# Token statistics phase: the layer-norm scaling moves from the Vector engine to GpSimd, and the Vector engine keeps only the statistics

A Trainium2 kernel in raw Bass, reviewed for correctness before it was run.

## The reference

~~~python
import numpy as np
import jax
import jax.numpy as jnp
def _softmax(x, axis=-1):
    return jax.nn.softmax(x, axis=axis)
def _gelu(x):
    return jax.nn.gelu(x, approximate=True)
def _silu(x):
    return jax.nn.silu(x)
def _sigmoid(x):
    return jax.nn.sigmoid(x)
def _layernorm(x, axis=-1, eps=1e-05):
    m = jnp.mean(x, axis=axis, keepdims=True)
    v = jnp.var(x, axis=axis, keepdims=True)
    return (x - m) / jnp.sqrt(v + eps)
def _scatter_add(tgt, idx, src, axis=0):
    return tgt.at[idx].add(src)
def _segment_sum(src, seg, n):
    return jax.ops.segment_sum(src, seg, n)
kernel_name = 'mk_macaron_d1_jaxref_r8_e040f0'
def setup_inputs(seed: int=0):
    np.random.seed(seed)
    _w = jnp.asarray
    def _L0_attn_setup():
        import jax, jax.numpy as jnp
        from jax import lax
        import numpy as np
        DIM = 128
        HEADS = 16
        B, N = (2, 256)
        def sn_dense(x, W, u, sigma_param):
            v = lax.stop_gradient(W @ u)
            v = lax.stop_gradient(v / jnp.linalg.norm(v, ord=2))
            u2 = lax.stop_gradient(W.T @ v)
            u2 = lax.stop_gradient(u2 / jnp.linalg.norm(u2, ord=2))
            sigma = jnp.einsum('c,cd,d->', v, W, u2)
            return x @ (sigma_param[0] / sigma * W)
        key = jax.random.key(seed)
        ks = jax.random.split(key, 5)
        std = 0.1
        batch = jax.random.normal(ks[0], (B, N, DIM), dtype=jnp.float32)
        W_qkv = jax.random.normal(ks[1], (DIM, 3 * DIM), dtype=jnp.float32) * std
        W_proj = jax.random.normal(ks[2], (DIM, DIM), dtype=jnp.float32) * std
        u_qkv = jax.random.normal(ks[3], (3 * DIM,), dtype=jnp.float32)
        u_qkv = u_qkv / jnp.linalg.norm(u_qkv)
        u_proj = jax.random.normal(ks[4], (DIM,), dtype=jnp.float32)
        u_proj = u_proj / jnp.linalg.norm(u_proj)
        sigma_qkv = jnp.ones((1,), dtype=jnp.float32)
        sigma_proj = jnp.ones((1,), dtype=jnp.float32)
        return {'batch': batch, 'W_qkv': W_qkv, 'u_qkv': u_qkv, 'sigma_qkv': sigma_qkv, 'W_proj': W_proj, 'u_proj': u_proj, 'sigma_proj': sigma_proj}
    _L0_attn_in = _L0_attn_setup()
    def _L0_ffn_setup():
        import jax, jax.numpy as jnp
        import numpy as np
        B, S, D, E, F = (4, 256, 128, 8, 512)
        MIN_CAPACITY = 4
        def _make_waff():
            g = D // E
            scale = E / D
            w = np.zeros((E, D), np.float32)
            for i in range(E):
                w[i, i * g:(i + 1) * g] = scale
            return jnp.asarray(w)
        key = jax.random.key(seed)
        ks = jax.random.split(key, 6)
        inputs = jax.random.normal(ks[0], (B, S, D), dtype=jnp.float32)
        W1 = jax.random.normal(ks[1], (E, D, F), dtype=jnp.float32) * (1.0 / np.sqrt(D))
        b1 = jnp.zeros((E, F), dtype=jnp.float32)
        W2 = jax.random.normal(ks[2], (E, F, D), dtype=jnp.float32) * (1.0 / np.sqrt(F))
        b2 = jnp.zeros((E, D), dtype=jnp.float32)
        return {'inputs': inputs, 'waff': _make_waff(), 'W1': W1, 'b1': b1, 'W2': W2, 'b2': b2, 'affinity_threshold': jnp.float32(0.5)}
    _L0_ffn_in = _L0_ffn_setup()
    _d = {'L0_attn_batch': _L0_attn_in['batch'], 'L0_attn_W_qkv': _L0_attn_in['W_qkv'], 'L0_attn_u_qkv': _L0_attn_in['u_qkv'], 'L0_attn_sigma_qkv': _L0_attn_in['sigma_qkv'], 'L0_attn_W_proj': _L0_attn_in['W_proj'], 'L0_attn_u_proj': _L0_attn_in['u_proj'], 'L0_attn_sigma_proj': _L0_attn_in['sigma_proj'], 'L0_ffn_waff': _L0_ffn_in['waff'], 'L0_ffn_W1': _L0_ffn_in['W1'], 'L0_ffn_b1': _L0_ffn_in['b1'], 'L0_ffn_W2': _L0_ffn_in['W2'], 'L0_ffn_b2': _L0_ffn_in['b2'], 'L0_ffn_affinity_threshold': _L0_ffn_in['affinity_threshold']}
    _x0 = _d['L0_attn_batch']
    _d['L0_attn_batch'] = jax.random.normal(jax.random.fold_in(jax.random.key(seed), 1), (32, 256, 128), dtype=_x0.dtype)
    del _x0
    return _d
def reference(L0_attn_batch, L0_attn_W_qkv, L0_attn_u_qkv, L0_attn_sigma_qkv, L0_attn_W_proj, L0_attn_u_proj, L0_attn_sigma_proj, L0_ffn_waff, L0_ffn_W1, L0_ffn_b1, L0_ffn_W2, L0_ffn_b2, L0_ffn_affinity_threshold):
    def _L0_attn_ref(batch, W_qkv, u_qkv, sigma_qkv, W_proj, u_proj, sigma_proj):
        import jax, jax.numpy as jnp
        from jax import lax
        import numpy as np
        DIM = 128
        HEADS = 16
        B, N = (2, 256)
        def sn_dense(x, W, u, sigma_param):
            v = lax.stop_gradient(W @ u)
            v = lax.stop_gradient(v / jnp.linalg.norm(v, ord=2))
            u2 = lax.stop_gradient(W.T @ v)
            u2 = lax.stop_gradient(u2 / jnp.linalg.norm(u2, ord=2))
            sigma = jnp.einsum('c,cd,d->', v, W, u2)
            return x @ (sigma_param[0] / sigma * W)
        b, n, d = batch.shape
        h = HEADS
        hd = d // h
        qkv = sn_dense(batch, W_qkv, u_qkv, sigma_qkv)
        q, k, v = jnp.split(qkv, 3, axis=-1)
        split_heads = lambda t: t.reshape(b, n, h, hd).transpose(0, 2, 1, 3)
        q, k, v = (split_heads(q), split_heads(k), split_heads(v))
        scale = hd ** (-0.5)
        att = jnp.einsum('bhqd,bhkd->bhqk', q, k) * scale
        causal = jnp.tril(jnp.ones((n, n), dtype=jnp.float32))
        big_neg = jnp.finfo(att.dtype).min
        att = jnp.where(causal[None, None] == 0, big_neg, att)
        att = jax.nn.softmax(att, axis=-1)
        x = jnp.einsum('bhqk,bhkd->bhqd', att, v)
        x = x.transpose(0, 2, 1, 3).reshape(b, n, d)
        x = sn_dense(x, W_proj, u_proj, sigma_proj)
        return x
    def _L0_ffn_ref(inputs, waff, W1, b1, W2, b2, affinity_threshold):
        import jax, jax.numpy as jnp
        import numpy as np
        B, S, D, E, F = (4, 256, 128, 8, 512)
        MIN_CAPACITY = 4
        def _make_waff():
            g = D // E
            scale = E / D
            w = np.zeros((E, D), np.float32)
            for i in range(E):
                w[i, i * g:(i + 1) * g] = scale
            return jnp.asarray(w)
        num = jnp.einsum('bsd,ed->bse', inputs, waff)
        x_norm = jnp.linalg.norm(inputs, axis=-1, keepdims=True)
        w_norm = jnp.linalg.norm(waff, axis=-1)
        aff = num / (x_norm * w_norm[None, None, :] + 1e-09)
        router_probs = jax.nn.softmax(aff, axis=-1)
        cap = jnp.floor(S * jax.nn.sigmoid(aff.mean() - affinity_threshold)).astype(jnp.int32)
        cap = jnp.minimum(jnp.maximum(cap, MIN_CAPACITY), S)
        tcr = jax.nn.one_hot(jnp.argmax(router_probs, axis=-1), E, dtype=inputs.dtype)
        order = jnp.argsort(-aff, axis=1)
        ranks = jnp.argsort(order, axis=1)
        ecr = (ranks < cap).astype(inputs.dtype)
        dispatch = tcr * ecr
        masks = jnp.moveaxis(dispatch, -1, 0)
        def body(acc, expert):
            W1e, b1e, W2e, b2e, me = expert
            xi = inputs * me[..., None]
            h = jax.nn.gelu(xi @ W1e + b1e, approximate=False)
            return (acc + (h @ W2e + b2e), None)
        out, _ = jax.lax.scan(body, jnp.zeros_like(inputs), (W1, b1, W2, b2, masks))
        return out
    x = L0_attn_batch
    x = x + 0.5 * _L0_ffn_ref(_layernorm(x, axis=-1), L0_ffn_waff, L0_ffn_W1, L0_ffn_b1, L0_ffn_W2, L0_ffn_b2, L0_ffn_affinity_threshold)
    x = x + _L0_attn_ref(_layernorm(x, axis=-1), L0_attn_W_qkv, L0_attn_u_qkv, L0_attn_sigma_qkv, L0_attn_W_proj, L0_attn_u_proj, L0_attn_sigma_proj)
    x = x + 0.5 * _L0_ffn_ref(_layernorm(x, axis=-1), L0_ffn_waff, L0_ffn_W1, L0_ffn_b1, L0_ffn_W2, L0_ffn_b2, L0_ffn_affinity_threshold)
    return x
_drawn_inputs = setup_inputs
def setup_inputs(seed=0):
    import zlib
    import numpy as np
    out = dict(_drawn_inputs(seed))
    spreads = {'L0_ffn_b1': (0.0, 0.1), 'L0_ffn_b2': (0.0, 0.1)}
    factors = {}
    for name, (base, spread) in spreads.items():
        noise = np.random.default_rng([zlib.crc32(name.encode()), seed]).standard_normal(out[name].shape)
        drawn = base * np.exp(spread * noise) if base else spread * noise
        out[name] = jnp.asarray(drawn.astype(out[name].dtype))
    for name, factor in factors.items():
        out[name] = (out[name] * factor).astype(out[name].dtype)
    return out
~~~

## The kernel before

This version passed the check below.

Parts that the change does not touch are left out, as marked.

~~~python
import numpy as np
import concourse.bass as bass
from concourse import mybir
from contextlib import ExitStack
F32 = mybir.dt.float32
BF16 = mybir.dt.bfloat16
I32 = mybir.dt.int32
ALU = mybir.AluOpType
ACT = mybir.ActivationFunctionType
AX = mybir.AxisListType
P = 128
D = 128
E, F = 8, 512
FC = F // P
B, S = 32, 256
TPB = S // P
T = B * S
NT = T // P
G = E + 1
NS = NT + G - 1
U = 8
BANK = 512
NSX = NS + U
XW = D + 4
H, HD = 16, 8
HP = H // 2
NQ = 4
ROWS = 96
MAGIC = 1.5 * 2 ** 23
LN_EPS = 1e-5
TIE = -1e-37
def ds(start, n):
    return bass.ds(start, n)
class Mem:
# ... lines 35 to 37 left out
    def clear(self):
        if self.sems:
            for n in range(min(self.sems), max(self.sems) + 1):
                if n in self.sems and n - 1 not in self.sems:
                    end = n
                    while end in self.sems:
# ... lines 44 to 46 left out
    def sb(self, name, shape, dt=F32):
        return self.ctx.enter_context(self.nc.sbuf_tensor(name, shape, dt))
    def ps(self, name, shape, dt=F32):
        size = int(np.prod(shape[1:]))
        whole = self.ctx.enter_context(self.nc.psum_tensor(name, [P, -(-size // BANK) * BANK], dt))
        out = whole[:, 0:size]
        return out if len(shape) == 2 else out.rearrange("p (a b) -> p a b", a=shape[1])
    def sem(self, name):
        sem = self.ctx.enter_context(self.nc.semaphore(name))
# ... lines 56 to 64 left out
def preamble(nc, m, io, c):
    ctx = ExitStack()
    with ctx:
# ... lines 68 to 100 left out
        N_SMALL = 10
# ... lines 102 to 185 left out
            pe.wait_ge(ask, 2)
            nc.tensor.matmul(pm[4][:, 0:2], c.ones[:, :], col[:, 2:4], start=True, stop=True).then_inc(told, 1)
            pe.wait_ge(ask, 3)
            for w in range(2):
                last = nc.tensor.matmul(pm[5][:, parts[w]], v_bc[w][:, :], w_raw[:, parts[w]], start=True, stop=True)
            last.then_inc(told, 1)
            pe.wait_ge(ask, 4)
            nc.tensor.matmul(pm[4][:, 0:2], c.ones[:, :], col[:, 2:4], start=True, stop=True).then_inc(told, 1)
            pe.wait_ge(b1_g, 1)
            pe.wait_ge(w_ffn, 32)
            for n in range(E * FC):
                last = nc.tensor.matmul(pm[2][0:E, 0:D], gelu_b1[:, n * E:(n + 1) * E], c.w2[:, n // FC, n % FC, :],
                                        start=(n == 0), stop=(n == E * FC - 1))
            last.then_inc(k_done, 1)
            pe.wait_ge(ask, 5)
            nc.tensor.matmul(pm[3][0:G, 0:D], c.ones[0:E, 0:G], b2_rows[:, :], start=True, stop=True).then_inc(told, 1)
        @blk.vector
        def _(dve):
            v = nc.vector
            s = Steps(dve, vstep)
            dve.wait_ge(picked, 2)
            v.tensor_reduce(sel[:, :], pick[:, :, :], axis=AX.X, op=ALU.add).then_inc(selected, 1)
            for k in range(NQ):
                v.memset(c.kb[k][0:ROWS, :, :, :].bitcast(F32), 0.0).then_inc(minus, 1)
                v.memset(c.qs[k][ROWS:P, :, :].bitcast(F32), 0.0).then_inc(minus, 1)
            v.memset(gelu_b1[:, :], 0.0).then_inc(filled, 1)
            v.memset(c.b1t[:, E, :], 0.0).then_inc(filled, 1)
            v.memset(c.cst[:, :, :], 0.0).then_inc(filled, 1)
            dve.wait_ge(ints, 4)
            for dst, src in ((c.iota[:, :], iota_i[:, :]), (c.part[:, :], part_i[:, :]),
                             (c.tile1[:, :], tile_i[:, :]), (c.down[:, :], down_i[:, :])):
                s.step(v.tensor_copy(dst, src))
            dve.wait_ge(w_in, 16 * N_SMALL)
            dve.wait_ge(small_t, 1)
            s.step(v.tensor_copy(c.waff_t[:, :], pm[1][:, 0:E]))
            v.tensor_tensor(sq[:, :], c.waff_t[:, :], c.waff_t[:, :], ALU.mult).then_inc(ask, 1)
            dve.wait_ge(told, 1)
            v.tensor_copy(sq[:, :], pm[1][:, 16:16 + E]).then_inc(powask, 1)
            dve.wait_ge(pows, 1)
            dve.wait_ge(early, 5)
            s.step(v.tensor_tensor(prod[:, :], w_raw[:, :], u_row[:, :], ALU.mult))
            for w in range(2):
                s.step(v.tensor_reduce(col[:, w:w + 1], prod[:, parts[w]], axis=AX.X, op=ALU.add))
            v.tensor_tensor(col[:, 2:4], col[:, 0:2], col[:, 0:2], ALU.mult).then_inc(ask, 1)
            dve.wait_ge(told, 2)
            v.tensor_copy(col[:, 4:6], pm[4][:, 0:2]).then_inc(powask, 1)
            dve.wait_ge(pows, 2)
            s.step(v.tensor_tensor(col[:, 0:2], col[:, 0:2], col[:, 8:10], ALU.mult))
            s.step(v.tensor_scalar(v_bc[0][:, :], c.ones[:, :], col[:, 0:1], None, ALU.mult))
            v.tensor_scalar(v_bc[1][:, :], c.ones[:, :], col[:, 1:2], None, ALU.mult).then_inc(ask, 1)
            dve.wait_ge(told, 3)
            s.step(v.tensor_copy(u2[:, :], pm[5][:, :]))
            s.step(v.tensor_tensor(prod[:, :], u2[:, :], u2[:, :], ALU.mult))
            s.step(v.tensor_reduce(col[:, 4:5], prod[:, parts[0]], axis=AX.X, op=ALU.add))
            v.tensor_reduce(col[:, 5:6], prod[:, parts[1]], axis=AX.X, op=ALU.add).then_inc(powask, 1)
            dve.wait_ge(powask, 3)
            s.step(v.tensor_tensor(prod[:, :], w_raw[:, :], u2[:, :], ALU.mult))
            for w in range(2):
                s.step(v.tensor_reduce(col[:, 6 + w:7 + w], prod[:, parts[w]], axis=AX.X, op=ALU.add))
            v.tensor_tensor(col[:, 2:4], col[:, 6:8], col[:, 0:2], ALU.mult).then_inc(ask, 1)
            dve.wait_ge(told, 4)
            dve.wait_ge(pows, 3)
            s.step(v.tensor_tensor(col[:, 12:14], pm[4][:, 0:2], col[:, 10:12], ALU.mult))
            s.step(v.reciprocal(col[:, 12:14], col[:, 12:14]))
            s.step(v.tensor_tensor(col[:, 14:16], col[:, 12:14], sig[:, :], ALU.mult))
            for i, out in enumerate((c.wq, c.wk)):
                s.step(v.tensor_scalar(out[:, :].rearrange("p (r d g) -> p r d g", r=2, d=HD),
                                       w_raw[:, i * D:(i + 1) * D].rearrange("p (g r d) -> p r d g", r=2, d=HD),
                                       col[:, 14:15], None, ALU.mult))
            s.step(v.tensor_scalar(c.wv[:, :], w_raw[:, 2 * D:3 * D], col[:, 14:15], None, ALU.mult))
            s.step(v.tensor_scalar(c.wproj[:, :], w_raw[:, parts[1]], col[:, 15:16], None, ALU.mult))
            dve.wait_ge(k_done, 1)
            s.step(v.memset(own_rows[:, :], 0.0))
            s.step(v.tensor_copy(own_rows[0:E, :], pm[2][0:E, 0:D]))
            v.tensor_tensor(b2_rows[:, :], b2_rows[:, :], own_rows[0:E, :], ALU.add).then_inc(ask, 1)
            dve.wait_ge(told, 5)
            s.step(v.tensor_tensor(const_rows[:, :], pm[3][0:G, 0:D], own_rows[:, :], ALU.subtract))
            for r in range(3):
                rows = const_rows if r == 0 else rest_rows
                s.step(v.tensor_copy(const_parts[:, r, :], rows[:, :]))
                v.tensor_tensor(rest_rows[:, :], rows[:, :], const_parts[:, r, :], ALU.subtract).then_inc(const_split, 1)
                dve.wait_ge(const_split, r + 1)
def token_stats(nc, m, io, c, x_dram):
    ctx = ExitStack()
    with ctx:
        t = Mem(nc, ctx)
        TS = 4
        NB = NT // TS
        NX = 4
        x_row = [t.sb(f"ts_x{k}", [P, TS, XW]) for k in range(NX)]
        bn = t.sb("ts_bn", [P, 2, TS, 6])
        vare = t.sb("ts_vare", [P, 2, TS, 2])
        powers = t.sb("ts_powers", [P, TS, 2])
        xn = [t.sb(f"ts_xn{k}", [P, TS, D]) for k in range(2)]
        xn_t = [t.sb(f"ts_xnt{k}", [P, TS * P]) for k in range(2)]
        p_t = [t.ps(f"ts_pt{k}", [P, TS * P]) for k in range(2)]
        p_n = [t.ps(f"ts_pn{k}", [P, TS, E]) for k in range(2)]
        x_in = [t.sem(f"ts_in{k}") for k in range(NX)]
        x_out = [t.sem(f"ts_out{k}") for k in range(NX)]
        pad, bn_done, mv_done, var_done, rstd, xnorm_done, xn_done, tr, tr_out, num, num_out = (
            t.sem(f"ts_{n}") for n in "pad bn mv var rstd xnorm xn tr tro num numo".split())
        passed = t.sem("ts_passed")
        blk = ctx.enter_context(nc.Block())
        x_v = x_dram.rearrange("(b k p) d -> p b k d", k=TS, p=P)
        row_v = io["rows"].rearrange("(b k p) w -> p b k w", k=TS, p=P)
        def wait(eng, s, n):
            if not isinstance(n, int) or n > 0:
                eng.wait_ge(s, n)
        def run(eng, step):
            for k in range(NX):
                step(k, k, k == 0, False)
            with eng.Fori(1, NB // NX - 1) as i:
                for k in range(NX):
                    step(i * NX + k, k, False, False)
            for k in range(NX):
                step(NB - NX + k, k, False, k == NX - 1)
        @blk.sync
        def _(sp):
            def load(b, k, first, last):
                if not isinstance(b, int) or b >= NX:
                    sp.wait_ge(x_out[k], (b - k) * (16 // NX))
                    sp.sem_inc(passed, 1)
                    sp.wait_ge(xn_done, (b - (NX - 1)) * TS)
                    sp.sem_inc(passed, 1)
                    sp.wait_ge(xnorm_done, b - (NX - 1))
                    sp.sem_inc(passed, 1)
                sp.dma_start(x_row[k][:, :, 0:D], x_v[:, ds(b, 1), :, :]).then_inc(x_in[k], 16)
            run(sp, load)
        @blk.gpsimd
        def _(pool):
            g = nc.gpsimd
            g.memset(powers[:, :, 0:1], -0.5).then_inc(pad, 1)
            g.memset(powers[:, :, 1:2], 0.5).then_inc(pad, 1)
            for k in range(NX):
                g.memset(x_row[k][:, :, D + 3:XW], 0.0).then_inc(pad, 1)
            pool.wait_ge(pad, NX + 2)
            def roots(b, k, first, last):
                pool.wait_ge(var_done, b + 1)
                g.tensor_tensor(x_row[k][:, :, D + 1:D + 3], vare[:, k % 2, :, :], powers[:, :, :], ALU.pow).then_inc(rstd, 1)
                pool.wait_ge(rstd, b + 1)
                g.tensor_tensor(c.xnorm[:, ds(b * TS, TS)], x_row[k][:, :, D + 1], x_row[k][:, :, D + 2], ALU.mult).then_inc(xnorm_done, 1)
            run(pool, roots)
        @blk.scalar
        def _(act):
            act.wait_ge(pad, NX + 2)
            def numbers(b, k):
                act.wait_ge(num, b + 1)
                nc.scalar.activation(c.num[:, ds(b * TS, TS), :], p_n[k % 2][:, :, :], ACT.Copy).then_inc(num_out, 1)
            def step(b, k, first, last):
                act.wait_ge(rstd, b + 1)
                act.dma_start(row_v[:, ds(b, 1), :, :], x_row[k][:, :, :]).then_inc(x_out[k], 16)
                act.wait_ge(tr, b * TS + TS)
                nc.scalar.activation(xn_t[k % 2][:, :], p_t[k % 2][:, :], ACT.Copy).then_inc(tr_out, 1)
                if not first:
                    numbers(b - 1, (k - 1) % NX)
                if last:
                    numbers(b, k)
            run(act, step)
            for k in range(NX):
                act.wait_ge(x_out[k], 16 * (NB // NX))
        @blk.vector
        def _(dve):
            v = nc.vector
            def stats(b, k):
                q = k % 2
                dve.wait_ge(x_in[k], b * (16 // NX) + (16 - k * (16 // NX)))
                for j in range(TS):
                    v.bn_stats(bn[:, q, j, :], x_row[k][:, j, 0:D]).then_inc(bn_done, 1)
                dve.wait_ge(bn_done, b * TS + TS)
                dve.sem_inc(passed, 1)
                for j in range(TS):
                    v.bn_aggr(x_row[k][:, j, D:D + 2], bn[:, q, j, :]).then_inc(mv_done, 1)
                dve.wait_ge(mv_done, b * TS + TS)
                v.tensor_copy(vare[:, q, :, 1], x_row[k][:, :, D + 1])
                v.tensor_scalar(vare[:, q, :, 0], x_row[k][:, :, D + 1], LN_EPS, None, ALU.add).then_inc(var_done, 1)
            def norm(b, k):
                dve.wait_ge(rstd, b + 1)
                wait(dve, tr, (b - 1) * TS)
                for j in range(TS):
                    v.tensor_scalar(xn[k % 2][:, j, :], x_row[k][:, j, 0:D], x_row[k][:, j, D:D + 1],
                                    x_row[k][:, j, D + 1:D + 2], ALU.subtract, ALU.mult).then_inc(xn_done, 1)
            def step(b, k, first, last):
                if first:
                    stats(b, k)
                if not last:
                    stats(b + 1, (k + 1) % NX)
                norm(b, k)
            run(dve, step)
        @blk.tensor
        def _(pe):
            def project(b, k):
                q = k % 2
                pe.wait_ge(tr_out, b + 1)
                wait(pe, num_out, b - 1)
                for j in range(TS):
                    last = nc.tensor.matmul(p_n[q][:, j, :], xn_t[q][:, j * P:(j + 1) * P], c.waff_t[:, :],
                                            start=True, stop=True)
                last.then_inc(num, 1)
            def step(b, k, first, last):
                q = k % 2
                for j in range(TS):
                    pe.wait_ge(xn_done, b * TS + (j + 1))
                    nc.tensor.transpose(p_t[q][:, j * P:(j + 1) * P], xn[q][:, j, :], c.ident[:, :]).then_inc(tr, 1)
                if not first:
                    project(b - 1, (k - 1) % NX)
                if last:
                    project(b, k)
            run(pe, step)
def consts(nc, m):
    class C:
        pass
    c = C()
    c.ident, c.ones = m.sb("ident", [P, P]), m.sb("ones", [P, P])
    c.identb, c.onesb, c.tri = (m.sb(n, [P, P], BF16) for n in ("identb", "onesb", "tri"))
    c.tie = m.sb("tie", [P, TPB, S])
    c.mask = m.sb("mask", [P, 4, P], BF16)
    c.iota, c.part, c.tile1, c.down = m.sb("iota", [P, P]), m.sb("part", [P, 1]), m.sb("tile1", [P, NT]), m.sb("down", [P, E])
    c.w1, c.w2 = m.sb("w1", [P, G, F]), m.sb("w2", [P, G, FC, D])
    c.b1t = m.sb("b1t", [P, G, FC])
    c.cst = m.sb("cst", [P, G, D], BF16)
    c.waff_t, c.wnorm, c.thr = m.sb("waff_t", [P, E]), m.sb("wnorm", [P, E]), m.sb("thr", [P, 1])
    c.wq, c.wk, c.wv, c.wproj = (m.sb(n, [P, D]) for n in ("wq", "wk", "wv", "wproj"))
    c.num, c.xnorm = m.sb("num", [P, NT, E]), m.sb("xnorm", [P, NT])
    c.qs = [m.sb(f"qs{k}", [P, HP, S], BF16) for k in range(NQ)]
    c.kb = [m.sb(f"kb{k}", [P, HP, 2, S], BF16) for k in range(NQ)]
    c.vp = [m.sb(f"vp{k}", [P, TPB, H, 32]) for k in range(NQ)]
    c.gidx, c.sidx = m.sb("gidx", [P, NSX], I32), m.sb("sidx", [P, NSX], I32)
    c.eid = m.sb("eid", [1, NSX], I32)
    return c
def route(nc, m, c, tag):
    ctx = ExitStack()
    with ctx:
        t = Mem(nc, ctx)
        def sb(name, shape, dt=F32):
            return t.sb(f"{tag}_{name}", shape, dt)
        def sem(name):
            return t.sem(f"{tag}_{name}")
        GT = G * NT
        den = sb("den", [P, NT, E])
        AHEAD = 2 * TPB
        both = sb("both", [P, NT + AHEAD, 2 * E])
        aff, hot = both[:, 0:NT, 0:E], both[:, 0:NT, E:2 * E]
        amax, wmax, weight = sb("amax", [P, NT]), sb("wmax", [P, NT]), sb("weight", [P, NT, E])
        cell = sb("cell", [P, 8])
        batch_s = [sb(f"batch{k}", [P, TPB, 2 * E]) for k in range(2)]
        batch_t = [sb(f"batcht{k}", [P, 2 * S]) for k in range(2)]
        beats = [sb(f"beats{k}", [P, S]) for k in range(2)]
        rank, kept = sb("rank", [P, NT]), sb("kept", [P, NT])
        taken = sb("taken", [P, G, NT], BF16)
        total, upto = sb("total", [P, GT]), sb("upto", [P, GT])
        one_row = sb("one_row", [P, GT])
        ends, count, tiles, tile_end, start, shift = (sb(n, [P, G]) for n in ("ends", "count", "tiles", "tend", "start", "shift"))
        place, slot, row, colp = sb("place", [P, GT]), sb("slot", [P, NT]), sb("row", [P, NT]), sb("colp", [P, NT])
        eid_f = [sb(f"eidf{k}", [P, NSX]) for k in range(2)]
        NR = 4
        at_p = [sb(f"atp{k}", [P, NR, P], BF16) for k in range(2)]
        at_s = [sb(f"ats{k}", [P, NR, NS], BF16) for k in range(2)]
        at_t = [sb(f"att{k}", [P, NR, 2, NS], BF16) for k in range(2)]
        zero = sb("zero", [P, 2 * NS], BF16)
        lo, src, gsrc, away = sb("lo", [P, NS]), sb("src", [P, NS]), sb("gsrc", [P, NS]), sb("away", [P, NS])
        ps_sum = t.ps(f"{tag}_ps_sum", [P, 1])
        ps_t = [t.ps(f"{tag}_ps_t{k}", [P, 2 * S]) for k in range(2)]
        ps_b = [t.ps(f"{tag}_ps_b{k}", [P, TPB, S]) for k in range(2)]
        ps_pre = [t.ps(f"{tag}_ps_pre{k}", [P, 512]) for k in range(2)]
        ps_inv = t.ps(f"{tag}_ps_inv", [P, 2 * NS])
        vs, made = sem("vs"), sem("made")
        sum_ask, sum_got, e_ask, e_got = sem("sum_ask"), sem("sum_got"), sem("e_ask"), sem("e_got")
        hot_done, cut, tr, tr_out, row_b, ranked = (sem(n) for n in ("hot", "cut", "tr", "tro", "rowb", "ranked"))
        taken_done, counted, copied = sem("taken_done"), sem("counted"), sem("copied")
        s_done, onehot, put, inv = (sem(n) for n in ("s_done", "onehot", "put", "inv"))
        blk = ctx.enter_context(nc.Block())
        ROW_CREDIT = 2
        HB = GT // 2
        @blk.gpsimd
        def _(pool):
            nc.gpsimd.memset(both[:, NT:NT + AHEAD, :], 0.0).then_inc(made, 1)
            for k in range(2):
                nc.gpsimd.memset(batch_t[k][:, :], 0.0).then_inc(made, 1)
            nc.gpsimd.memset(zero[:, :], 0.0).then_inc(made, 1)
            nc.gpsimd.memset(one_row[:, :], 1.0).then_inc(made, 1)
            nc.gpsimd.memset(c.gidx[:, NS:NSX], 0).then_inc(made, 1)
            nc.gpsimd.memset(c.sidx[:, NS:NSX], 0).then_inc(made, 1)
        @blk.scalar
        def _(act):
            act.wait_ge(e_ask, 1)
            nc.scalar.activation(cell[:, 2:3], cell[:, 1:2], ACT.Exp, scale=-1.0).then_inc(e_got, 1)
            act.wait_ge(hot_done, 1)
            act.wait_ge(made, 7)
            for b in range(2):
                nc.scalar.activation(batch_s[b][:, :, :], both[:, b * TPB:(b + 1) * TPB, :], ACT.Copy).then_inc(cut, 1)
            with act.Fori(0, B // 2) as i:
                for k in range(2):
                    b = i * 2 + k
                    act.wait_ge(tr, b * 4 + 4)
                    act.wait_ge(row_b, b + 1)
                    nc.scalar.activation(batch_t[k][0:E, :], ps_t[k][0:E, :], ACT.Copy).then_inc(tr_out, 1)
                    nc.scalar.activation(batch_s[k][:, :, :], both[:, ds(b * TPB + 2 * TPB, TPB), :], ACT.Copy).then_inc(cut, 1)
        @blk.tensor
        def _(pe):
            pe.wait_ge(sum_ask, 1)
            nc.tensor.matmul(ps_sum[:, :], c.ones[:, :], cell[:, 0:1], start=True, stop=True).then_inc(sum_got, 1)
            pe.sem_inc(row_b, ROW_CREDIT)
            def as_rows(b, k):
                pe.wait_ge(cut, b + 1)
                for w in range(2):
                    for j in range(TPB):
                        nc.tensor.transpose(ps_t[k][0:E, w * S + j * P:w * S + (j + 1) * P],
                                            batch_s[k][:, j, w * E:(w + 1) * E], c.ident[:, :]).then_inc(tr, 1)
            as_rows(0, 0)
            with pe.Fori(0, B // 2) as i:
                for k in range(2):
                    b = i * 2 + k
                    as_rows(b + 1, (k + 1) % 2)
                    pe.wait_ge(tr_out, b + 1)
                    pe.wait_ge(ranked, b * TPB + TPB)
                    for j in range(TPB):
                        last = nc.tensor.matmul(ps_b[k][:, j, :], batch_t[k][:, S + j * P:S + (j + 1) * P],
                                                batch_t[k][:, 0:S], start=True, stop=True)
                    last.then_inc(row_b, 1)
            pe.wait_ge(taken_done, 2)
            flat = taken[:, :, :].rearrange("p g t -> p (g t)")
            for h in range(2):
                nc.tensor.matmul(ps_pre[h][:, 0:HB], c.onesb[:, :], flat[:, h * HB:(h + 1) * HB], start=True, stop=True).then_inc(counted, 1)
            for h in range(2):
                pe.wait_ge(copied, h + 1)
                nc.tensor.matmul(ps_pre[h][:, 0:HB], c.tri[:, :], flat[:, h * HB:(h + 1) * HB], start=True, stop=True).then_inc(counted, 1)
            nc.tensor.matmul(ps_inv[:, :], zero[:, 0:P], zero[:, :], start=True, stop=False, skip_group_check=True)
# ... lines 513 to 521 left out
        def _(dve):
# ... lines 523 to 537 left out
            dve.wait_ge(sum_got, 1)
            v.scalar_tensor_tensor(cell[:, 1:2], ps_sum[:, :], 1.0 / (T * E), c.thr[:, :], ALU.mult, ALU.subtract).then_inc(e_ask, 1)
            dve.wait_ge(e_got, 1)
            s.step(v.tensor_scalar(cell[:, 3:4], cell[:, 2:3], 1.0, None, ALU.add))
# ... lines 542 to 544 left out
            with dve.Fori(0, B // 2) as i:
                for k in range(2):
                    b = i * 2 + k
                    dve.wait_ge(row_b, b + (1 + ROW_CREDIT))
                    for j in range(TPB):
                        dve.wait_ge(ranked, b * TPB + (j + 2 * TPB - 1))
                        v.scalar_tensor_tensor(beats[j][:, :], ps_b[k][:, j, :], amax[:, ds(b * TPB + j, 1)],
                                               c.tie[:, j, :], ALU.subtract, ALU.is_gt,
                                               accum_out=rank[:, ds(b * TPB + j, 1)]).then_inc(ranked, 1)
            dve.wait_ge(ranked, NT + 2 * TPB)
# ... lines 555 to 564 left out
            s.step(v.tensor_copy(count[:, :], ends[:, :]))
            s.step(v.tensor_tensor(count[:, 1:G], ends[:, 1:G], ends[:, 0:G - 1], ALU.subtract))
            s.step(v.tensor_scalar(tiles[:, :], count[:, :], 1.0 / P, (P - 1) / P - 0.49609375, ALU.mult, ALU.add))
            s.step(v.tensor_scalar(tiles[:, :], tiles[:, :], MAGIC, None, ALU.add))
            s.step(v.tensor_scalar(tiles[:, :], tiles[:, :], MAGIC, None, ALU.subtract))
            s.step(v.tensor_tensor_scan(tile_end[:, :], one_row[:, 0:G], tiles[:, :], 0.0, ALU.mult, ALU.add))
            s.step(v.tensor_tensor(start[:, :], tile_end[:, :], tiles[:, :], ALU.subtract))
            s.step(v.tensor_tensor(shift[:, :], count[:, :], ends[:, :], ALU.subtract))
            s.step(v.scalar_tensor_tensor(shift[:, :], start[:, :], float(P), shift[:, :], ALU.mult, ALU.add))
            grid = "p (g t) -> p g t"
            s.step(v.tensor_tensor(upto[:, :], upto[:, :], total[:, :], ALU.subtract))
            s.step(v.tensor_tensor(upto[:, :].rearrange(grid, g=G), upto[:, :].rearrange(grid, g=G),
                                   bc(shift[:, :], [P, G, NT], 2), ALU.add))
# ... lines 578 to 583 left out
            s.step(v.tensor_scalar(row[:, :], row[:, :], MAGIC, None, ALU.add))
            s.step(v.tensor_scalar(row[:, :], row[:, :], MAGIC, None, ALU.subtract))
            s.step(v.scalar_tensor_tensor(colp[:, :], row[:, :], float(-P), slot[:, :], ALU.mult, ALU.add))
            grid = [P, NR, NS]
# ... lines 588 to 612 left out
def experts(nc, m, io, c, tag, y_dram):
    ctx = ExitStack()
    with ctx:
# ... lines 616 to 618 left out
        NU = NS // 2
        NR, NN, NX, NB = 8, 8, 3, 4
        NORM, TURN, FETCH, BEND = 4, 3, 4, 3
        IDS = 8
        x_row = [t.sb(f"{tag}_x{k}", [P, 2, XW]) for k in range(NR)]
        y_row = [t.sb(f"{tag}_y{k}", [P, 2, D]) for k in range(NR)]
        xn = [t.sb(f"{tag}_xn{k}", [P, D]) for k in range(NN)]
        xn_t = [t.sb(f"{tag}_xnt{k}", [P, 2, P]) for k in range(NX)]
        hid_t = [t.sb(f"{tag}_ht{k}", [P, FC, P]) for k in range(NB)]
        w1_own = [t.sb(f"{tag}_w1own{k}", [P, F]) for k in range(NB)]
# ... lines 629 to 632 left out
        y_out = [sem(f"yout{k}") for k in range(NR)]
        xn_done, x_tr, x_tr_out, up, gelu, down, y_done, w1_done = (
            sem(n) for n in ("xn", "xtr", "xtro", "up", "gelu", "down", "y", "w1"))
        blk = ctx.enter_context(nc.Block())
        rows = io["rows"]
# ... lines 638 to 647 left out
        def _(pool):
            def gather(j):
                s = (j // 2) % NR
                pool.indirect_dma_start(x_row[s][:, j % 2, :], None, rows,
                                        bass.IndirectOffsetOnAxis(ap=c.gidx[:, j:j + 1], axis=0)).then_inc(x_in[s], 16)
            for j in range(2 * NR):
# ... lines 654 to 667 left out
        def _(act):
            a = nc.scalar
            def turn_x(i):
                act.wait_ge(x_tr, 2 * i + 2)
                wait(act, up, 2 * (i - NX) + 2)
                a.activation(xn_t[i % NX][:, :, :], ps_x[i % 2], ACT.Copy).then_inc(x_tr_out, 1)
            def bend(j, e):
                act.wait_ge(up, j + 1)
# ... lines 676 to 689 left out
        def _(pe):
            te = nc.tensor
            def turn_x(i):
                wait(pe, x_tr_out, i - 1)
                for j in (2 * i, 2 * i + 1):
                    pe.wait_ge(xn_done, j + 1)
                    te.transpose(ps_x[i % 2][:, j % 2, :], xn[j % NN][:, :], c.ident[:, :]).then_inc(x_tr, 1)
            def expand(j):
                pe.wait_ge(x_tr_out, j // 2 + 1)
                pe.wait_ge(w1_done, j + 1)
                wait(pe, gelu, j - NB + 1)
                for f in range(FC):
                    last = te.matmul(ps_h[j % NB][:, f, :], w1_own[j % NB][:, f * P:(f + 1) * P], xn_t[(j // 2) % NX][:, j % 2, :],
                                     start=True, stop=True, skip_group_check=True)
                last.then_inc(up, 1)
# ... lines 705 to 724 left out
        def _(dve):
            v = nc.vector
            def norm(j):
                s = (j // 2) % NR
                if j % 2 == 0:
                    dve.wait_ge(x_in[s], 32 * (j // 2 // NR + 1))
                wait(dve, x_tr, j - NN + 1)
                x = x_row[s]
                v.tensor_scalar(xn[j % NN][:, :], x[:, j % 2, 0:D], x[:, j % 2, D:D + 1], x[:, j % 2, D + 1:D + 2],
                                ALU.subtract, ALU.mult).then_inc(xn_done, 1)
            def fetch(j, e):
                wait(dve, up, j - NB + 1)
                v.tensor_copy(w1_own[j % NB][:, :], c.w1[:, ds(e, 1), :].rearrange("p a f -> p (a f)")).then_inc(w1_done, 1)
            def finish(i):
                s = i % NR
                dve.wait_ge(down, 2 * i + 2)
                wait(dve, y_out[s], 32 * (i // NR))
                v.scalar_tensor_tensor(y_row[s][:, :, :], ps_y[i % 2], 0.5, x_row[s][:, :, 0:D], ALU.mult, ALU.add).then_inc(y_done, 1)
            for i in range(-NORM, NU):
                for j in (2 * i, 2 * i + 1):
                    if j + 2 * NORM < NS:
                        norm(j + 2 * NORM)
                    if 0 <= j + FETCH < NS:
                        if (j + FETCH) % IDS == 0:
# ... lines 749 to 752 left out
def attention(nc, m, io, c, x_dram):
    ctx = ExitStack()
    with ctx:
# ... lines 756 to 759 left out
        PER_CG = 4
        NP = 12
        RING = 12
        LAG = 4
        QUERY_TILES = [[(1, 7)], [(1, 8)], [(1, 9)], [(1, 10)], [(1, 11)], [(2, 0)],
                       [(2, 1)], [(2, 2)], [(2, 3)], [(2, 4)], [(2, 5)], [(2, 6)]]
        SCALE = HD ** -0.5
        xa, xr, x2 = two("xa", [P, TPB, D + 2]), two("xr", [P, TPB, D]), two("x2", [P, TPB, XW])
        bn, vare = two("bn", [P, TPB, 6]), two("vare", [P, TPB])
        bn2, vare2 = two("bn2", [P, TPB, 6]), two("vare2", [P, TPB, 2])
        xn, xt = two("xn", [P, TPB, D]), two("xt", [P, S])
        xn2, x2t = two("xn2", [P, TPB, D]), two("x2t", [P, S])
        part, rest = two("part", [P, 6, S], BF16), two("rest", [P, 2 * S])
# ... lines 773 to 783 left out
        qkd = [nc.dram_tensor(f"at_qkd{k}", (6 * P, S), BF16, kind="Internal").ap() for k in range(2)]
        xa_in, xr_in, row_out = ([sem(f"{n}{k}") for k in range(2)] for n in ("xa_in", "xr_in", "row_out"))
        qk_in, m_in = ([sem(f"{n}{k}") for k in range(NQ)] for n in ("qk_in", "m_in"))
        part_out = [sem(f"part_out{k}") for k in range(2)]
        (zeroed, mv1, bnd1, var1, rstd1, xn_done, xt_tr, xt_out, qk_mm, a_done, r_done, b_done, part_done,
         v_mm, v_out, pre_done, maxed, cuts, mp_done, mt_tr, mt_out, main_done, exped, masked, pv_done, ot_out,
         otr, rd, on_done, ont_tr, ont_out, proj_mm, x2_done, bnd2, mv2, var2, rstd2, xn2_done, x2t_tr, x2t_out, num_mm,
         num_out) = (sem(n) for n in (
             "zeroed mv1 bnd1 var1 rstd1 xn_done xt_tr xt_out qk_mm a_done r_done b_done part_done "
             "v_mm v_out pre_done maxed cuts mp_done mt_tr mt_out main_done exped masked pv_done ot_out "
             "otr rd on_done ont_tr ont_out proj_mm x2_done bnd2 mv2 var2 rstd2 xn2_done x2t_tr x2t_out num_mm "
# ... lines 795 to 797 left out
        NZ = 2 + 3
# ... lines 799 to 824 left out
        def _(sp):
            sp.wait_ge(zeroed, NZ)
            def turn(b, k, has):
                if has(4):
                    wait(sp, xn_done, (b + 3) * TPB)
                    sp.dma_start(xa[k % 2][:, :, 0:D], x_v[:, ds(b + 4, 1), :, :]).then_inc(xa_in[k % 2], 16)
                if has(0):
# ... lines 832 to 856 left out
        def _(pool):
# ... lines 858 to 863 left out
            def turn(b, k, has):
                for u in range(NP):
# ... lines 866 to 878 left out
                    if u == 5 and has(3):
                        q = (k + 1) % 2
                        wait(pool, b_done, b + 4)
                        g.tensor_tensor(part[q][:, 2:4, :], rest[q][:, :].rearrange("p (a n) -> p a n", a=2), part[q][:, 1:5:3, :],
                                        ALU.subtract).then_inc(part_done, 1)
                    if u == 5 and has(1):
                        n, q = b + 1, (k + 1) % 2
# ... lines 886 to 889 left out
                        wait(pool, cuts, n * 3 + 1)
                        g.tensor_tensor(nr[q][:, :, :], flat, mp[q][:, :, 0, :], ALU.subtract).then_inc(cuts, 1)
                        wait(pool, cuts, n * 3 + 2)
                        pool.sem_inc(passed, 1)
                        g.tensor_copy(mp[q][:, :, 1, :], nr[q][:, :, :]).then_inc(cuts, 1)
                        wait(pool, cuts, n * 3 + 3)
                        g.tensor_tensor(mp[q][:, :, 2, :], nr[q][:, :, :], mp[q][:, :, 1, :], ALU.subtract).then_inc(mp_done, 1)
                    if u == 8 and has(4):
                        wait(pool, var1, b + 5)
# ... lines 899 to 960 left out
        def _(pe):
            te = nc.tensor
            def turn(b, k, has):
# ... lines 964 to 1011 left out
                def small(u):
                    if u == 0 and has(3):
                        wait(pe, xn_done, (b + 4) * TPB)
                        wait(pe, mt_out, b + 1)
                        if isinstance(b, int):
                            wait(pe, v_out, b + 3)
                        for j in range(TPB):
                            te.transpose(mi[0][:, j * P:(j + 1) * P], xn[(k + 1) % 2][:, j, :], c.ident[:, :]).then_inc(xt_tr, 1)
                    if u == 3 and has(-2):
                        wait(pe, xn2_done, (b - 1) * TPB)
# ... lines 1022 to 1082 left out
        def _(dve):
# ... lines 1084 to 1096 left out
            def normalise(out, x, done):
                for j in range(TPB):
                    v.tensor_scalar(out[:, j, :], x[:, j, 0:D], x[:, j, D:D + 1], x[:, j, D + 1:D + 2],
                                    ALU.subtract, ALU.mult).then_inc(done, 1)
            def turn(b, k, has):
                for u in range(NP):
# ... lines 1103 to 1121 left out
                    if u == 3 and has(3):
# ... lines 1123 to 1125 left out
                        v.tensor_tensor(rest[h][:, :].rearrange("p (a n) -> p a n", a=2), mi[0].rearrange("p (a n) -> p a n", a=2), part[h][:, 0:6:5, :],
                                        ALU.subtract).then_inc(r_done, 1)
                    if u == 5 and has(-1):
                        q = (k - 1) % 2
# ... lines 1130 to 1141 left out
                    if u == 10 and has(4):
                        wait(dve, rstd1, b + 5)
                        wait(dve, xt_tr, (b + 3) * TPB)
                        normalise(xn[k % 2], xa[k % 2], xn_done)
                    if u == 9 and has(-1):
                        q = (k - 1) % 2
# ... lines 1148 to 1157 left out
def macaron(nc, io, out):
    ctx = ExitStack()
    with ctx:
        m = Mem(nc, ctx)
        c = consts(nc, m)
        io["rows"] = nc.dram_tensor("rows", (T, XW), F32, kind="Internal").ap()
        x1 = nc.dram_tensor("x1", (T, D), F32, kind="Internal").ap()
# ... lines 1165 to 1171 left out
_INS = {
# ... lines 1173 to 1186 left out
def kernel(**inputs):
# ... lines 1188 to 1191 left out
    for short, (name, shape) in _INS.items():
        a = np.ascontiguousarray(inputs[name]).reshape(shape)
        arrays[f"in_{short}_dram"] = a
        io[short] = nc.dram_tensor(f"in_{short}_dram", shape, mybir.dt.from_np(a.dtype), kind="ExternalInput").ap()
    out = nc.dram_tensor("out_0_dram", (T, D), F32, kind="ExternalOutput").ap()
# ... lines 1197 to 1200 left out
~~~

## The change

The Vector engine carried both the batch-norm statistics and the four normalising `tensor_scalar` operations of every block in `token_stats`. The change gives the normalisation to GpSimd, which already computes the reciprocal root and so has the scale at hand. The Vector engine then streams statistics for one block after another, with no look-ahead arrangement. PE still takes `xn` through `xn_done`, and the buffer wait on `tr` moves along with the writes.

~~~diff
--- before.py
+++ after.py
@@ -322,8 +322,12 @@
             def roots(b, k, first, last):
                 pool.wait_ge(var_done, b + 1)
                 g.tensor_tensor(x_row[k][:, :, D + 1:D + 3], vare[:, k % 2, :, :], powers[:, :, :], ALU.pow).then_inc(rstd, 1)
                 pool.wait_ge(rstd, b + 1)
+                wait(pool, tr, (b - 1) * TS)
+                for j in range(TS):
+                    g.tensor_scalar(xn[k % 2][:, j, :], x_row[k][:, j, 0:D], x_row[k][:, j, D:D + 1],
+                                    x_row[k][:, j, D + 1:D + 2], ALU.subtract, ALU.mult).then_inc(xn_done, 1)
                 g.tensor_tensor(c.xnorm[:, ds(b * TS, TS)], x_row[k][:, :, D + 1], x_row[k][:, :, D + 2], ALU.mult).then_inc(xnorm_done, 1)
             run(pool, roots)
         @blk.scalar
         def _(act):
@@ -357,20 +361,10 @@
                     v.bn_aggr(x_row[k][:, j, D:D + 2], bn[:, q, j, :]).then_inc(mv_done, 1)
                 dve.wait_ge(mv_done, b * TS + TS)
                 v.tensor_copy(vare[:, q, :, 1], x_row[k][:, :, D + 1])
                 v.tensor_scalar(vare[:, q, :, 0], x_row[k][:, :, D + 1], LN_EPS, None, ALU.add).then_inc(var_done, 1)
-            def norm(b, k):
-                dve.wait_ge(rstd, b + 1)
-                wait(dve, tr, (b - 1) * TS)
-                for j in range(TS):
-                    v.tensor_scalar(xn[k % 2][:, j, :], x_row[k][:, j, 0:D], x_row[k][:, j, D:D + 1],
-                                    x_row[k][:, j, D + 1:D + 2], ALU.subtract, ALU.mult).then_inc(xn_done, 1)
             def step(b, k, first, last):
-                if first:
-                    stats(b, k)
-                if not last:
-                    stats(b + 1, (k + 1) % NX)
-                norm(b, k)
+                stats(b, k)
             run(dve, step)
         @blk.tensor
         def _(pe):
             def project(b, k):
~~~

## The check

The check is the build for the chip, then a run in the instruction-level simulator with its race detector on. The run must end, and the outputs must be finite and agree with the reference within bounds. The ways it can end:

A. it passes
B. a data race: two accesses to the same memory (SBUF, PSUM or DRAM) that nothing orders, a PSUM bank conflict among them
C. a semaphore race: a wait that different increments can meet, or an increment or clear that is not ordered with a wait and can change what the wait sees
D. deadlock or hang: instructions wait on each other for ever, whether the build finds the cycle, the simulator stops, or the run times out
E. NaN or inf turns up in an output or on the way
F. wrong values: finite, but they differ from the reference by more than the check allows
G. a read of memory that was never written or still holds another tile's data, or an access out of bounds
H. the build refuses the kernel: no space, an operand or instruction that the hardware rules do not allow, or a check of the builder such as low-precision accumulation
I. the chip stops the program with an error

## The review, before the run

Sizes: NT = 64, TS = 4, NB = 16, NX = 4. Blocks 0–3 are peeled, `Fori(1, 3)` covers blocks 4–11, and blocks 12–15 are peeled. `x_row` has four slots. `xn`, `bn`, `vare`, `p_t` and `xn_t` have two.

**`vare` (least trust).** DVE writes `vare[:, q, :, :]` at the end of `stats(b)`. Pool reads it in `roots(b)` with `g.tensor_tensor(x_row[k][:, :, D + 1:D + 3], vare[:, k % 2, :, :], powers..., ALU.pow)`.
- Read after write is covered by `pool.wait_ge(var_done, b + 1)`.
- Write after read needs `stats(b + 2)` to follow the pow of block b.
- In the old code, `norm(b)` ran on DVE between `stats(b + 1)` and `stats(b + 2)`. It opened with `dve.wait_ge(rstd, b + 1)`, and `rstd` is the pow's own increment. That wait protected the slot, and it is now gone from DVE.

What is left on DVE is `x_in`, `bn_done` and `mv_done`. The last two are DVE's own increments. For `x_in`:
- Blocks 0–3 load with no condition, since `load` waits only when `b >= NX`. DVE may therefore run `stats(0)`, `stats(1)` and `stats(2)` without hearing from Pool. `stats(2)` writes `vare[:, 0]`, which the pow of block 0 reads. No chain of waits joins the two.
- Later, `load(b + 2)` waits for `xn_done` at `(b - 1) * TS`, for `xnorm_done` at `b - 1`, and for the store of block b−2. All of these reach only block b−2. Example: `load(6)` proves that `roots(2)` finished, while `stats(6)` overwrites the slot that `roots(4)` reads.

The input ring lets DVE run four blocks ahead, but `vare` has two slots. Pool now does four extra [128,128] operations per block and also stalls on `tr`, so the lead can really occur. If the timing went badly, a block would get another block's variance. A detector based on ordering needs no bad timing.

**`bn`.** Written and read on DVE only. `stats(b)` waits for `mv_done` of its own block, so the reuse in `stats(b + 2)` is safe.

**`x_row`.** Columns D and D+1 come from `bn_aggr`. Pool overwrites D+1 and D+2 after `var_done`, and then waits on `rstd` before the scale is read. The next load of the slot waits on `x_out`, `xn_done` and `xnorm_done` of block b−4. DVE's reads precede those through `var_done`. Safe.

**`xn`.** Pool writes slot k % 2 after `wait(pool, tr, (b - 1) * TS)`, which means the transposes of block b−2 are done. For b = 0 and 1 the wait is rightly skipped. PE reads after `xn_done` reaches `b * TS + j + 1`. Pool is now the only incrementer, four per block, 64 in all. Safe.

**PSUM and `xn_t`.** `p_t`, `p_n` and `xn_t` keep their waits on `tr_out`, `num` and `num_out`. Safe.

**Deadlock.** `roots(b)` needs the transposes of block b−2. Those need `xn` of b−2 and the projection of b−3, and nothing there needs block b. DVE and SP wait only backwards. No cycle.

**Semaphores.** `var_done` could already run ahead of Pool's wait in the old version. All its increments come from one in-order engine. The `x_in[k]` threshold equals 16(i+1) for b = 4i+k, and the next increment of that semaphore follows block b's normalisation.

**Operands and numerics.** The GpSimd `tensor_scalar` uses SBUF operands only, in fp32, with [P,1] scalars. It does the same arithmetic as before and touches no PSUM.

The open place is the reuse of `vare`: a DVE write against a Pool read, first between `stats(2)` and `roots(0)`.

Chances: A 4%, B 87%, C 2%, D 1%, E 1%, F 3%, G 0.5%, H 1%, I 0.5%.

Forecast: B

## The result

The version failed with a data race.

~~~text
RaceCondition: Single-core race (core 0)
WRITE(ts_vare) without proper synchronization with prior op READ(ts_vare) which is Pool instruction #45, but this WRITE is only synchronized with Pool instructions through #38.
Prior Instruction I-433 :  PL TensorTensor wait:S[ts_var]>=1 out=[dt.float32@ts_x0_set+129:[[528, 128], [132, 4], [1, 2]]] in=[dt.float32@ts_vare_set:[[16, 128], [1, 8]], dt.float32@ts_powers_set:[[8, 128], [1, 8]]] op=AluOpType.pow  update:S[ts_rstd]++1
Current Instruction I-781 : DVE TensorCopy wait:S[ts_mv]>=12 out=[dt.float32@ts_vare_set+1:[[16, 128], [2, 4]]] in=[dt.float32@ts_x2_set+129:[[528, 128], [132, 4]]] 
~~~

## The repair

A later version passed the same check. Against the failing version:

~~~diff
--- before.py
+++ after.py
@@ -317,19 +317,21 @@
             g.memset(powers[:, :, 0:1], -0.5).then_inc(pad, 1)
             g.memset(powers[:, :, 1:2], 0.5).then_inc(pad, 1)
             for k in range(NX):
                 g.memset(x_row[k][:, :, D + 3:XW], 0.0).then_inc(pad, 1)
             pool.wait_ge(pad, NX + 2)
             def roots(b, k, first, last):
                 pool.wait_ge(var_done, b + 1)
                 g.tensor_tensor(x_row[k][:, :, D + 1:D + 3], vare[:, k % 2, :, :], powers[:, :, :], ALU.pow).then_inc(rstd, 1)
                 pool.wait_ge(rstd, b + 1)
+                pool.sem_inc(passed, 1)
                 wait(pool, tr, (b - 1) * TS)
+                pool.sem_inc(passed, 1)
                 for j in range(TS):
                     g.tensor_scalar(xn[k % 2][:, j, :], x_row[k][:, j, 0:D], x_row[k][:, j, D:D + 1],
                                     x_row[k][:, j, D + 1:D + 2], ALU.subtract, ALU.mult).then_inc(xn_done, 1)
                 g.tensor_tensor(c.xnorm[:, ds(b * TS, TS)], x_row[k][:, :, D + 1], x_row[k][:, :, D + 2], ALU.mult).then_inc(xnorm_done, 1)
             run(pool, roots)
         @blk.scalar
         def _(act):
             act.wait_ge(pad, NX + 2)
             def numbers(b, k):
@@ -353,18 +355,20 @@
             def stats(b, k):
                 q = k % 2
                 dve.wait_ge(x_in[k], b * (16 // NX) + (16 - k * (16 // NX)))
                 for j in range(TS):
                     v.bn_stats(bn[:, q, j, :], x_row[k][:, j, 0:D]).then_inc(bn_done, 1)
                 dve.wait_ge(bn_done, b * TS + TS)
                 dve.sem_inc(passed, 1)
                 for j in range(TS):
                     v.bn_aggr(x_row[k][:, j, D:D + 2], bn[:, q, j, :]).then_inc(mv_done, 1)
+                wait(dve, rstd, b - 1)
+                dve.sem_inc(passed, 1)
                 dve.wait_ge(mv_done, b * TS + TS)
                 v.tensor_copy(vare[:, q, :, 1], x_row[k][:, :, D + 1])
                 v.tensor_scalar(vare[:, q, :, 0], x_row[k][:, :, D + 1], LN_EPS, None, ALU.add).then_inc(var_done, 1)
             def step(b, k, first, last):
                 stats(b, k)
             run(dve, step)
         @blk.tensor
         def _(pe):
             def project(b, k):
~~~

## Which parts matter

Each of these was run through the same check:

- only the part of the repair at lines 326 to 327 (from `wait(pool, tr, (b - 1) * TS)`) of the failing version: failed with a data race, as before
- only the part of the repair at lines 362 to 362 (from `dve.wait_ge(mv_done, b * TS + TS)`) of the failing version: passed the check

## Why

**The fault.** `vare` is `[P, 2, TS, 2]`, so it has two slots chosen by `b % 2`, and block b+2 reuses the slot of block b. DVE writes the slot at the end of `stats`. Pool reads it in `roots` with `g.tensor_tensor(x_row[k][:, :, D + 1:D + 3], vare[:, k % 2, :, :], powers[:, :, :], ALU.pow)`. The increment `var_done` tells Pool when the slot is full. After the change, nothing tells DVE, before it writes the slot again, that the slot has been read.

Before the change DVE ran `stats(b + 1)` and then `norm(b)` in each step but the last, and `norm(b)` began with `dve.wait_ge(rstd, b + 1)`. That wait was there so the scale could be read. Because `rstd` is incremented by the pow itself, the wait also proved that the pow of block b had read its slot before DVE reached `stats(b + 2)`. Moving `norm` to Pool removed the wait from DVE, while the writer of `vare` stayed on DVE.

**How the message arises.** The current instruction waits for `S[ts_mv]>=12`. The code waits for `b * TS + TS`, and 2·4 + 4 = 12, so this is block 2. Its input is `ts_x2` and its output starts at `ts_vare_set+1`, so it is the `tensor_copy` into `vare[:, 0, :, 1]`. The prior instruction waits for `S[ts_var]>=1` and writes `ts_x0`, so it is the pow of block 0 reading `vare[:, 0]`.

DVE's waits up to that point are on `x_in`, `bn_done` and `mv_done`. The last two are DVE's own. The loads of blocks 0 to 3 are unconditional, so `x_in` carries no news of Pool either. The checker therefore finds DVE synchronised with Pool only through #38, while the pow is #45.

The six Pool memsets and then the pow would make seven instructions after #38. That fits if waits are not numbered, but the numbering rule is not shown.

The later trips are no better. `load(b)` proves that `roots` finished through block b−4, and `stats(b)` needs the pow of block b−2.

**What repairs it.** `wait(dve, rstd, b - 1)` does, standing before the two writes to `vare`. At block 2 it demands `rstd` at 1, which is the pow of block 0. In general a value of b−1 means the pows of blocks 0 to b−2 are complete. For b = 0 and 1 the helper skips it, since both slots are fresh. This restores the strength of the old wait. It is a cure, because the writer now waits on the completion of the read.

The runs of parts agree. The DVE part alone, which is this wait and the `dve.sem_inc(passed, 1)` after it, passed. The Pool part alone, two `pool.sem_inc(passed, 1)` lines, failed as before, so it has nothing to do with this race.

**What is not settled.** The wait and its neighbouring `dve.sem_inc(passed, 1)` were not run apart. No line of `token_stats` waits on `passed`, so the increment cannot hold anything back, and the ordering must come from the wait. Why the `passed` increments are placed between waits is not shown. Whether the failing version would also have given wrong values was not run, since the check stopped at the race.

## On a chip

It could do harm: if Pool fell far enough behind DVE, the pow of block b would read the variance of block b+2 and that block would be scaled wrongly, and no line of `token_stats` would notice. That nothing orders the two rests on the code. The Trainium skill's "Trainium Architecture — The Big Picture" says that the engines run independently and that unsynchronised access to the same memory is a real hazard; whether Pool ever falls that far behind on a chip was not run.

## The review in hindsight

The review was right, in letter and in place. The deciding step was asking what else the removed line had been doing: "That wait protected the slot, and it is now gone from DVE." It then listed what DVE still waits on and showed that `bn_done` and `mv_done` are DVE's own and that `x_in` says nothing of Pool for blocks 0–3.

It named the first clash, "between `stats(2)` and `roots(0)`", which is the pair in the tool's message.

It also worked the steady state by example: `load(6)` proves that `roots(2)` finished (its wait for `xn_done` at 12 covers blocks 0 to 2), while `stats(6)` overwrites the slot that `roots(4)` reads. That shows the four-slot input ring could not stand in for the two-slot `vare`. Its finding that the other buffers and semaphores were safe is consistent with the pass of the DVE part of the repair alone. One detail of its deadlock paragraph is off by one: PE issues the transposes of block b−2 after `project(b - 4)` and before `project(b - 3)`. The conclusion that there is no cycle stands.

## What to carry to other kernels

When work moves from one engine to another, list every wait that leaves the old engine and ask which buffers it protected besides the one it names. A wait for a result often also proves that the producer has read its inputs, and so guards the reuse of those input slots. For each buffer that the old engine still writes, compute which block its remaining waits prove finished and compare that with the slot count. A deeper ring upstream, such as four input slots, does not by itself protect a two-slot buffer behind it.
